# A change to a kernel

A Trainium2 kernel in raw Bass. Each change is traced through the code before it is run; then its result is given, and at the end why.

## The inputs

The reference program's inputs, by name, type and shape:

~~~text
x: float32 [4, 256, 256]
fside_BxS2xS2_0: float32 [4, 256, 256]
ctx_1024: float32 [4, 256, 128]
L0_attn_w_kv_a: float32 [256, 320]
L0_attn_q_a_gamma: float32 [192]
L0_attn_w_qb: float32 [192, 3072]
L0_attn_kv_a_gamma: float32 [64]
L0_attn_w_kvb: float32 [64, 4096]
L0_attn_w_o: float32 [2048, 256]
L0_ffn_router_w: float32 [32, 256]
L0_ffn_e_bias: float32 [32]
L0_ffn_W_gate: float32 [32, 256, 128]
L0_ffn_W_up: float32 [32, 256, 128]
L0_ffn_W_down: float32 [32, 128, 256]
L0_ffn_shared_gate: float32 [256, 256]
L0_ffn_shared_up: float32 [256, 256]
L0_ffn_shared_down: float32 [256, 256]
~~~

## The kernel

This version passes the check below. Parts that the changes do not touch are left out, as marked.

~~~python
from contextlib import ExitStack
import concourse.bass as bass
from concourse import mybir
ALU = mybir.AluOpType
ACT = mybir.ActivationFunctionType
AX = mybir.AxisListType
F32 = mybir.dt.float32
BF16 = mybir.dt.bfloat16
U32 = mybir.dt.uint32
P = 128
B, S, D = 4, 256, 256
NT = B * S // P
NJ = S // P
KD = D // P
NH, DN, DR, DV, QL, KL = 16, 128, 64, 128, 192, 64
DQK = KL + DR
# ... lines 17 to 22 stand in the diff
SLOTS = E * CAP
NS = SLOTS // P
XG = 4
NG_E = E // XG
XR = 64
NPAIR = E // 2
# ... lines 29 to 31 left out
MIXED = (5, 6, 7)
FINISH = ("combine", 0), ("mix", 5), ("combine", 1), ("mix", 6), ("combine", 2), ("combine", 3), ("mix", 7), (
    "combine", 4)
I = 128
WE = 2 * KD * I + D
NVEC = QL + KL + E
NFOLD = QL + 2 * KL + D
SM_SCALE = 1.0 / float(DN + DR) ** 0.5
# ... lines 40 to 52 stand in the diff
CROSS_AND_ROUTE = (
    ("x_stats", 0), ("x_norm", 2), ("x_T", 4), ("x_smooth", 2), ("x_scale", 1), ("x_back", 4),
    ("x_qscale", 1), ("x_round", 2), ("x_qT", 4), ("x_mm", 3), ("x_tanh", 1), ("x_gate", 1), ("x_smooth2", 2),
# ... lines 56 to 63 stand in the diff
FILL = (
    ("x_stats", ("r_groups", 2)), ("x_norm", ("r_best", 2)), ("x_T", ("r_choose", 2)),
# ... lines 66 to 74 left out
def plan():
# ... lines 76 to 83 stand in the diff
        places[at - 4].append(("ln1_stats", b))
        places[at - 2].append(("ln1_norm", b))
        for t in (2 * b, 2 * b + 1):
# ... lines 87 to 94 stand in the diff
        places[4 * NH * b + (WX_AT if b else WX_FIRST)].append(("wx", b))
        if b == B - 1:
            break
        at = 4 * NH * (b + 1) + Y_AT
# ... lines 99 to 105 left out
        for kind, gap in CROSS_AND_ROUTE:
            at += gap if b < B - 2 else min(gap, 3)
            if b == B - 2 and kind.startswith("scatter"):
                break
# ... lines 110 to 116 stand in the diff
            elif what == "scores":
                steps.append(("scores", hn))
            elif what == "norm" and hn >= 1:
                steps.append(("norm", hn - 1))
            elif what == "probsT" and hn >= 3:
# ... lines 122 to 131 stand in the diff
    steps += [("norm", NHU - 1), ("probsT", NHU - 3), ("y_first", 2 * b), ("probsT", NHU - 2),
              ("pv", NHU // 2 - 2), ("y_first", 2 * b + 1), ("probsT", NHU - 1)]
    steps += [step for step in left[:n] if step[0] != "r_logit"] + [("pv", NHU // 2 - 1), ("tail",)]
# ... lines 135 to 139 left out
    for kind, _ in CROSS_AND_ROUTE:
# ... lines 141 to 162 left out
    steps += [("gather", t) for t in range(NT) if t not in MIXED]
    steps += FINISH
    return steps
# ... lines 166 to 172 stand in the diff
    "s_gate": [("sg", 1)], "s_up": [("su", 1)], "s_down": [("sd", 1)],
# ... lines 174 to 176 left out
class Ring:
    def __init__(self, steps):
        self.at = {}
        filled, emptied, n = [0] * NBANK, [0] * NBANK, 0
        ring = list(range(NBANK))
        self.before_attention = None
        for step in steps:
            if step[0] == "attention":
# ... lines 185 to 201 stand in the diff
    y_dram = nc.dram_tensor("expert_out", (E * XR, D), F32, kind="Internal").ap()
    with ExitStack() as stack:
        def sb(name, shape, dt=F32):
            return stack.enter_context(nc.sbuf_tensor(name, shape, dt))
        def sem(name):
            return stack.enter_context(nc.semaphore(name))
        psum = stack.enter_context(nc.psum_tensor("psum", [P, NBANK, 512], F32))
        ps_pt = psum[:, BANK_PT, :]
        ps_o = psum[:, BANK_O, :]
        cst = sb("consts", [P, NCONST])
# ... lines 212 to 217 left out
        vec = sb("vectors", [P, NVEC])
        gam_q, gam_kv, bias_e = vec[:, 0:QL], vec[:, QL:QL + KL], vec[:, QL + KL:]
# ... lines 220 to 225 left out
        reg_b = sb("region_b", [P, 8192])
        reg_c = sb("region_c", [P, 4096])
        reg_g = sb("region_g", [P, 4096])
        reg_h = sb("region_h", [P, 4096])
# ... lines 230 to 242 stand in the diff
        def ybuf(g):
            o = (NS * D + g * 2 * D) % (NG_E * 2 * D)
            return reg_h[:, o:o + 2 * D]
# ... lines 246 to 254 left out
        def gate_up_of(e):
            return home(e)[:, 0:2 * KD * I].rearrange("p (k m) -> p k m", k=KD)
        def down_of(e):
# ... lines 258 to 264 stand in the diff
        act_s = reg_t[:, 1024:2048].rearrange("p (u k t) -> p u k t", u=2, k=2)
        th = reg_t[:, 2048:3072].rearrange("p (u q) -> p u q", u=4)
        hE = reg_r[:, 0:512].rearrange("p (u q) -> p u q", u=2)
        hET = reg_r[:, 512:1024].rearrange("p (u q) -> p u q", u=2)
        hn_f = reg_r[:, 0:512].rearrange("p (j d) -> p j d", j=NJ)
# ... lines 270 to 276 stand in the diff
        meta = reg_r[:, 1024 + NLATE:1024 + NLATE + 9 * NPAIR].rearrange("p (i m) -> p i m", i=NPAIR)
        wsel = reg_r[:, 1600:1600 + 5 * NPAIR].rearrange("p (m i) -> p m i", m=5)
        onehot = reg_b[:, 2048:8192].rearrange("p (i t) -> p i t", i=NPAIR)
        zeros = reg_g[:, 3584:4096]
        ssq = sb("sum_squares", [P, NT, 2])
# ... lines 282 to 289 stand in the diff
        stats = sb("bn_stats", [P, 2, 6])
        mv = sb("mean_var", [P, 3, NT, 2])
# ... lines 292 to 303 left out
        sc = sb("scores", [P, 3, NJ * E])
# ... lines 305 to 313 left out
        scat = sb("slot_scatter", [P, NT, TOPK], U32)
# ... lines 315 to 335 stand in the diff
        block = stack.enter_context(nc.Block())
        def c_(o, n):
            return cst[:, o:o + n]
        ident = c_(C_ID, P)
        masks = c_(C_MASK, 2 * P)
        def bank(item):
            return psum[:, ring.at[item][0], :]
        def wait_empty(eng, item):
            k, before, _, _ = ring.at[item]
            if before:
                eng.wait_ge(bank_emptied[k], before)
        def wait_filled(eng, item):
            k, _, filled, _ = ring.at[item]
            eng.wait_ge(bank_filled[k], filled)
        def wait_emptied(eng, item):
            k, _, _, after = ring.at[item]
            eng.wait_ge(bank_emptied[k], after)
        def fills(ins, item):
            ins.then_inc(bank_filled[ring.at[item][0]], 1)
        def empties(ins, item):
            ins.then_inc(bank_emptied[ring.at[item][0]], 1)
        step_no = {}
        for step in steps:
            kind = "ln" if step[0] in ("ln1_stats", "x_stats", "r_stats") else step[0]
            step_no[step] = sum(1 for k in step_no.values() if k[0] == kind), kind
# ... lines 361 to 386 stand in the diff
            sp.dma_start(cxT[:], ctx_t).then_inc(ld["cx"], 16)
            sp.dma_start(rwT[:], router_t).then_inc(ld["rw"], 16)
            sp.dma_start(shT[:], shared_t).then_inc(ld["sh"], 16)
            sp.wait_ge(sg["zeros_ready"], 1)
            xz = xp_dram.rearrange("(p a) d -> p (a d)", p=P)
# ... lines 392 to 409 stand in the diff
            sp.dma_start(late, consts[:, NCONST:NCONST + NLATE]).then_inc(ld["late"], 16)
            for b in range(B):
                sp.wait_ge(scattered[b], 16 * NJ * TOPK)
# ... lines 413 to 417 left out
            for side in range(2):
                sp.dma_start(meta[side * XR:side * XR + CAP], slots[side, :, :, W_TOK:]).then_inc(ld["meta"], 16)
            yv = y_dram.rearrange("(i p) d -> p i d", p=P)
            def store_outputs(i):
                wait_emptied(sp, ("dn", i))
                sp.dma_start(yv[:, 2 * i:2 * i + 2, :], ybuf(i).rearrange("p (i d) -> p i d", i=2)
                             ).then_inc(y_stored[i], 16)
            for e in range(NHOME, E):
                if (e - NHOME) % XG == 0:
                    wait_filled(sp, ("dn", (e - NHOME) // XG))
# ... lines 428 to 433 left out
            for i, (_, t) in enumerate(FINISH):
                sp.wait_ge(sg["combined"], i + 1)
                sp.dma_start(ov[:, t, :], xres[:, t, :]).then_inc(sg["out_stored"], 16)
            sp.wait_ge(sg["out_stored"], 16 * NT)
        @block.tensor
        def _(pe):
            def mm(out_, lhsT, rhs, first=True, last=True):
                return nc.tensor.matmul(out_, lhsT, rhs, start=first, stop=last)
# ... lines 442 to 445 left out
            def turn(out_, in_, idn=None):
                return nc.tensor.transpose(out_, in_, ident if idn is None else idn)
            def bf(item):
                return bank(item).bitcast(BF16)
            for step in steps:
                kind, a = step[0], step[1:]
                if kind == "setup":
                    pe.wait_ge(ld["consts"], 16)
                elif kind == "hT":
                    t, = a
                    pe.wait_ge(sg["h_ready"], nth("ln1_stats", t // NJ) + 1)
# ... lines 457 to 460 left out
                elif kind == "fused":
                    t, = a
                    if t == 0:
                        pe.wait_ge(ld["wkva"], 16)
# ... lines 465 to 470 left out
                elif kind == "latT":
                    t, = a
# ... lines 473 to 480 stand in the diff
                    wait_empty(pe, step)
                    for i in range(2):
# ... lines 483 to 514 stand in the diff
                    b, n = hn // NH, hn % NH
# ... lines 516 to 530 stand in the diff
                    if hn >= 1:
# ... lines 532 to 535 left out
                elif kind == "pv":
# ... lines 537 to 539 left out
                    if pr % 2 == 0 and pr:
# ... lines 541 to 550 stand in the diff
                    pe.wait_ge(sg["exp_done"], NHU)
                    pe.wait_ge(sg["probsT_copied"], NHU)
                    pe.wait_ge(sg["heads_copied"], NHU // GH)
# ... lines 554 to 566 left out
                elif kind == "x_T":
                    b, = a
                    item = ("xT", b)
                    pe.wait_ge(sg["h_ready"], nth("x_stats", b) + 1)
# ... lines 571 to 576 left out
                elif kind == "x_back":
                    b, = a
                    for item, src in ((("xs", b), xsT), (("ws", b), wsT)):
                        if item[0] == "xs":
                            wait_emptied(pe, ("xT", b))
                        else:
                            pe.wait_ge(sg["scaledT_w"], b + 1)
# ... lines 584 to 589 left out
                elif kind == "x_qT":
                    b, = a
                    item = ("xqT", b)
                    if b == 0:
                        pe.wait_ge(sg["consts_ready"], 1)
                    pe.wait_ge(sg["q_ready"], b + 1)
# ... lines 596 to 736 left out
                elif kind == "mix":
                    t, = a
                    pe.wait_ge(sg["onehot_ready"], NPAIR)
                    wait_emptied(pe, ("dn", NG_E - 1))
                    wait_empty(pe, step)
                    c0 = MIXED.index(t) * P
# ... lines 743 to 753 left out
                elif kind == "down":
# ... lines 755 to 758 left out
                    for pair in range(XG // 2):
                        for side in range(2):
                            e = g * XG + 2 * pair + side
                            c0 = pair * P + side * XR
# ... lines 763 to 766 left out
        def _(act):
            def copy(out_, in_, scale=1.0):
                return nc.scalar.activation(out_, in_, ACT.Copy, scale=scale)
            for step in steps:
                kind, a = step[0], step[1:]
                if kind == "hT":
                    t, = a
                    wait_filled(act, step)
                    if t >= 2:
                        wait_filled(act, ("fused", t - 2))
                    empties(copy(hT_f[:, t % 2, :], bank(step)[:, 0:256]), step)
                elif kind == "fused":
                    t, = a
                    wait_filled(act, step)
                    if t >= 1:
                        act.wait_ge(sg["squares_ready"], t)
                        act.wait_ge(sg["lat_ready"], t)
# ... lines 784 to 789 left out
                elif kind == "latT":
                    t, = a
# ... lines 792 to 817 stand in the diff
                    pr = probs[:, hn % 4, :]
# ... lines 819 to 822 left out
                elif kind == "probsT" and a[0] % 2 != PT_DVE:
# ... lines 824 to 827 left out
                    copy(probsT[:, hn % 4, :], ps_pt[:, 0:384]).then_inc(sg["probsT_copied"], 1)
# ... lines 829 to 839 left out
                elif kind == "x_scale":
                    b, = a
                    act.wait_ge(sg["smooth_ready"], b + 1)
# ... lines 843 to 848 left out
                elif kind == "x_qscale":
                    b, = a
                    act.wait_ge(sg["inv_ready"], b + 1)
# ... lines 852 to 868 left out
                elif kind == "x_tanh":
                    b, = a
                    wait_emptied(act, ("h1", b))
                    nc.scalar.activation(gu[:, 2, :], gu[:, 0, :], ACT.Tanh, scale=0.5).then_inc(sg["gate_tanh"], 1)
# ... lines 873 to 939 left out
        def _(dve):
# ... lines 941 to 959 left out
            for step in steps:
                kind, a = step[0], step[1:]
                if kind == "setup":
                    v.memset(zeros, 0.0).then_inc(sg["zeros_ready"], 1)
                    link(v.memset(ones_bf[:], 1.0))
                elif kind == "ln1_stats":
                    b, = a
                    dve.wait_ge(ld[f"x{b}"], 16)
                    ln_stats(0, b)
                elif kind == "ln1_norm":
# ... lines 970 to 974 left out
                    if b == 0:
                        dve.wait_ge(ld["consts"], 16)
                        v.tensor_copy(id_bf[:], ident)
                        v.tensor_copy(tri_bf[:], c_(C_TRI, P)).then_inc(sg["consts_ready"], 1)
                elif kind == "latents":
                    t, = a
                    if t == 0:
                        dve.wait_ge(ld["vec"], 16)
                    dve.wait_ge(sg["rms_ready"], t + 1)
# ... lines 984 to 992 stand in the diff
                    kp = fused_s[:, QL + KL:QL + KL + DR]
                    o = (t % NJ) * DR
                    v.tensor_tensor(kr[:, 0, :], kp, c_(C_COS + o, DR), ALU.mult)
# ... lines 996 to 1026 stand in the diff
                    link(v.reciprocal(rsum[:, hn, :], sums[:, hn, :]))
                    pr = probs[:, hn % 4, :]
# ... lines 1029 to 1031 left out
                elif kind == "scores":
                    hn, = a
                    dve.wait_ge(sg["scores_ready"], hn + 1)
# ... lines 1035 to 1042 left out
                elif kind == "probsT":
                    hn, = a
                    if hn % 2 == PT_DVE:
# ... lines 1046 to 1048 left out
                        v.tensor_copy(probsT[:, hn % 4, :], ps_pt[:, 0:384]).then_inc(sg["probsT_copied"], 1)
                elif kind == "y_add":
# ... lines 1051 to 1054 left out
                    if t == NT - 1:
                        v.memset(xpT[:, :, SLOTS:], 0.0).then_inc(sg["padding_ready"], 1)
                elif kind == "wx":
                    b, = a
                    if b == 0:
                        dve.wait_ge(ld["fs"], 16)
                        dve.wait_ge(ld["cx"], 16)
# ... lines 1062 to 1112 left out
                    v.tensor_scalar(qb[:], qa, ROUND, ROUND, ALU.add, ALU.subtract).then_inc(sg["q_ready"], 1)
# ... lines 1114 to 1287 left out
                    empties(v.scalar_tensor_tensor(es[:, 1, :], es[:, 0, :], 1.0, bank(("sg", b)),
                                                   ALU.add, ALU.mult), ("sg", b))
# ... lines 1290 to 1320 left out
                elif kind == "slot_weights":
                    dve.wait_ge(ld["late"], 16)
                    dve.wait_ge(ld["meta"], 32)
# ... lines 1324 to 1330 left out
                elif kind == "onehot":
                    i, = a
                    if i == 0:
                        wait_filled(dve, ("dn", (SLOTS_A + SLOTS_B - 1) // XG))
                    v.tensor_scalar(onehot[:, i, :], late[:, NPAIR:], meta[:, i, 0:1], wsel[:, TOPK, i:i + 1],
                                    ALU.is_equal, ALU.mult).then_inc(sg["onehot_ready"], 1)
# ... lines 1337 to 1342 left out
                elif kind == "combine":
# ... lines 1344 to 1347 left out
                    for k in range(TOPK):
                        n = (t % 2) * TOPK + k
                        dve.wait_ge(gathered[n], 16 * (t // 2 + 1))
                        ins = v.scalar_tensor_tensor(xres[:, t, :], gbuf[:, n, :], wtok[:, t, k:k + 1],
# ... lines 1352 to 1356 left out
        def _(pool):
# ... lines 1358 to 1363 left out
            for step in steps:
                kind, a = step[0], step[1:]
                if kind == "setup":
# ... lines 1367 to 1375 stand in the diff
                    tt = slice(NJ * b, NJ * (b + 1))
                    pool.wait_ge(sg["ln_stats"], nth(*step) + 1)
# ... lines 1378 to 1380 left out
                elif kind == "fused":
                    t, = a
                    pool.wait_ge(sg["squares_ready"], t + 1)
                    link(g.tensor_scalar(weps[:, t, :], ssq[:, t, :], EPS_RMS, None, ALU.add))
# ... lines 1385 to 1395 stand in the diff
                    g.tensor_tensor(sm[:, b, 4:6], sm[:, b, 2:4], pos_half[:].broadcast_to([P, 2]), ALU.pow
                                    ).then_inc(sg["smooth_root"], 1)
# ... lines 1398 to 1419 left out
                elif kind == "gather":
                    t, = a
                    if t == 0:
                        pool.wait_ge(sg["gather_ready"], B)
# ... lines 1424 to 1427 left out
                    for k in range(TOPK):
                        n = (t % 2) * TOPK + k
                        g.indirect_dma_start(
                            out=gbuf[:, n, :], out_offset=None, in_=y_dram,
                            in_offset=bass.IndirectOffsetOnAxis(ap=gath[:, t, k:k + 1], axis=0),
# ... lines 1433 to 1439 stand in the diff
    c[:, C_TRI:C_TRI + P] = i[:, None] < i[None, :]
    freq = (1.0 / np.float32(10000.0) ** (np.arange(0, DR, 2, dtype=np.float32) / np.float32(DR))).astype(np.float32)
    for j in range(NJ):
        angle = (np.arange(P, dtype=np.float32) + np.float32(j * P))[:, None] * freq[None, :]
        cos, sin = np.cos(angle).astype(np.float32), np.sin(angle).astype(np.float32)
# ... lines 1445 to 1456 stand in the diff
    f = {n: np.asarray(a) for n, a in inputs.items()}
    wqb = f["L0_attn_w_qb"].reshape(QL, NH, DN + DR)
    wkvb = f["L0_attn_w_kvb"].reshape(KL, NH, 2 * DN)
    wo = f["L0_attn_w_o"].reshape(NH, P, D)
    fold = np.concatenate([wqb[:, :, 0:DN].transpose(2, 1, 0), wkvb[:, :, 0:DN].transpose(2, 1, 0),
                           wkvb[:, :, DN:].transpose(2, 1, 0), wo.transpose(1, 0, 2)], 2)
    tiled = lambda a, k: a.reshape((k, P) + a.shape[1:]).swapaxes(0, 1)
    gate, up, down = (f["L0_ffn_W_" + n] for n in ("gate", "up", "down"))
# ... lines 1465 to 1483 stand in the diff
    import numpy as _np
# ... lines 1485 to 1490 left out
    for name, a in given.items():
        arrays[f"in_{name}_dram"] = a
        args.append(nc.dram_tensor(f"in_{name}_dram", a.shape, _mybir.dt.from_np(a.dtype), kind="ExternalInput").ap())
    args.append(nc.dram_tensor("out_0_dram", (B, S, D), F32, kind="ExternalOutput").ap())
# ... lines 1495 to 1497 left out
~~~

## The check

Each version is built for the chip and then run in the instruction-level simulator with its race detector on. The run must end, and the outputs must be finite and agree with the reference within bounds. A version can fail by a data race, a semaphore race, a deadlock, NaN or inf, wrong values, a read of memory that it has not written, or a refusal by the build. The simulator fills memory that was never written with NaN and refuses most reads of bytes that still belong to an earlier tile.

## Change 1, to the kernel above

~~~diff
--- before.py
+++ after.py
@@ -17,6 +17,7 @@
 HC = 4
 GH = 4
 NHU = B * NH
+NCH = NHU // HC
 E, TOPK, NG, TKG = 32, 4, 8, 3
 EG = E // NG
 CAP = 40
@@ -40,13 +41,15 @@
 EPS_LN, EPS_RMS, EPS_Q, QMAX = 1e-5, 1e-6, 1e-6, 127.0
 ROUND = 12582912.0
 NOSLOT = 4096.0
-BANK_S, BANK_PT, BANK_O, BANK_Q, BANK_W = 0, 2, 3, 4, 5
+BANK_S, BANK_PT, BANK_O, BANK_R, BANK_W = 0, 2, 3, 4, 5
 NBANK = 8
 PT_DVE = 0
 C_ID, C_MASK, C_TRI, C_COS, C_SIN, C_I32, C_I8, C_SLOT0 = 0, 128, 384, 512, 640, 768, 800, 808
 C_TOKEN = 840
 NCONST = C_TOKEN + NT
+NROPE = 3 * S
 C_EXPERT, C_MIXED = NCONST, NCONST + NPAIR
+C_ROPE = C_MIXED + 128 * len(MIXED)
 NLATE = NPAIR + len(MIXED) * P
 SLOTS_A, SLOTS_B, SLOTS_C = 9, 10, 5
 NHOME = SLOTS_A + SLOTS_B + SLOTS_C
@@ -56,8 +59,8 @@
     ("x_scale2", 1), ("x_back2", 4), ("x_qscale2", 1), ("x_round2", 2), ("x_qT2", 4), ("x_mm2", 3),
     ("r_stats", 1), ("r_norm", 2), ("r_T", 4), ("r_logit", 3), ("r_groups", 1), ("r_best", 0),
     ("r_choose", 1), ("r_weights", 2), ("r_pos", 4), ("r_slots", 1)) + tuple((f"scatter{i}", 4) for i in range(NJ * TOPK))
-EVEN_SLOT = ("scores", 0, "norm", 1, "q", "probsT", 2, "qT", 3)
-ODD_SLOT = ("norm", "scores", "rope", 0, "probsT", 1, "pv", 2, 3)
+EVEN_SLOT = ("scores", 0, "norm", 1, "q_rope", "probsT", "rope", "q_latent", 2, 3)
+ODD_SLOT = ("norm", "scores", 0, "probsT", 1, "pv", 2, 3)
 Y_AT, WX_AT, WX_FIRST = 19, 55, 11
 PREP_AT = (4, 0), (5, 3), (6, 10), (7, 13)
 FRONT_AT, FRONT_GAPS, FRONT_NEXT = (6, 36, 50), (0, 2, 5, 8), 4
@@ -76,8 +79,7 @@
     places = [[] for _ in range(4 * NHU + 200)]
     steps = [("setup",), ("ln1_stats", 0), ("ln1_norm", 0), ("hT", 0), ("hT", 1), ("fused", 0), ("fused", 1),
              ("latents", 0), ("latents", 1), ("prepM", 0), ("latT", 0), ("prepM", 1), ("latT", 1),
-             ("q", 0, 0), ("rope", 0, 0), ("q", 1, 0), ("rope", 1, 0), ("prepM", 2), ("prepM", 3),
-             ("qT", 0, 0), ("qT", 1, 0), ("q", 0, 1), ("rope", 0, 1)]
+             ("q_rope", 0), ("rope", 0), ("q_latent", 0), ("prepM", 2), ("prepM", 3)]
     for p, at in PREP_AT:
         places[at].append(("prepM", p))
     for b, at in zip((1, 2, 3), FRONT_AT):
@@ -87,8 +89,6 @@
             for kind, gap in zip(("hT", "fused", "latents", "latT"), FRONT_GAPS):
                 places[at + gap].append((kind, t))
             at += FRONT_NEXT
-    units = [(NJ * b + j, c) for b in range(B) for c in range(NH // HC) for j in range(NJ)]
-    ahead = 3
     def late(kind, b):
         return ("scatter", b, int(kind[7:])) if kind.startswith("scatter") else (kind, b)
     for b in range(B):
@@ -110,7 +110,7 @@
             places[at].append(late(kind, b))
     steps += [("attention",)]
     for hn in range(NHU):
-        u = hn // 2 + ahead
+        u = hn // HC + 1
         for what in ODD_SLOT if hn % 2 else EVEN_SLOT:
             if what in (0, 1, 2, 3):
                 steps += places[4 * hn + what]
@@ -122,10 +122,8 @@
                 steps.append(("probsT", hn - 3))
             elif what == "pv" and hn >= 5:
                 steps.append(("pv", (hn - 5) // 2))
-            elif what in ("q", "rope") and u < len(units):
-                steps.append((what,) + units[u])
-            elif what == "qT" and u <= len(units):
-                steps.append(("qT",) + units[u - 1])
+            elif what in ("q_rope", "rope", "q_latent") and hn % HC < 2 and u < NCH:
+                steps.append((what, u))
     b = B - 1
     left = [step for place in places[4 * NHU:] for step in place]
     n = left.index(("r_groups", b - 1)) if ("r_groups", b - 1) in left else 0
@@ -166,7 +164,7 @@
 ITEMS = {
     "hT": [("hT", 1)], "fused": [("fused", 1)], "latT": [("latT", 1)],
     "prepM": [("prepM", 1)],
-    "q": [("q", 1)], "qT": [("qT", 1)], "y_first": [("y", 1)],
+    "q_rope": [("q_rope", 1), ("q_latent", 1)], "y_first": [("y", 1)],
     "x_T": [("xT", 1)], "x_back": [("xs", 1), ("ws", 1)], "x_qT": [("xqT", 1), ("xb", 1)],
     "x_mm": [("h1", 1)], "x_back2": [("as", 1)], "x_qT2": [("aqT", 1), ("wb", 1)], "x_mm2": [("h2", 1)],
     "r_T": [("h3T", 1)], "r_logit": [("logit", 1)], "r_pos": [("pos", 1)],
@@ -185,17 +183,17 @@
                 self.before_attention = list(emptied)
                 ring = list(range(BANK_W, NBANK))
             elif step[0] == "tail":
-                ring = list(range(NBANK))
+                ring, n = list(range(NBANK)), 0
             for name, empties in ITEMS.get(step[0], []):
-                if name == "q" and self.before_attention:
-                    k = BANK_Q
+                if name == "q_rope" and self.before_attention:
+                    k = BANK_R
                 else:
                     k = ring[n % len(ring)]
                     n += 1
                 self.at[(name,) + step[1:]] = (k, emptied[k], filled[k] + 1, emptied[k] + empties)
                 filled[k] += 1
                 emptied[k] += empties
-def decoder_layer(nc, x, w_kv_a, vectors, fold, rope0, rope1, fside_t, ctx_t, router_t, shared_t, experts, consts, out):
+def decoder_layer(nc, x, w_kv_a, vectors, fold, rope0, rope1, rope_t, fside_t, ctx_t, router_t, shared_t, experts, consts, out):
     steps = plan()
     ring = Ring(steps)
     xp_dram = nc.dram_tensor("expert_rows", (SLOTS, XW), F32, kind="Internal").ap()
@@ -230,13 +228,18 @@
         def folded(h):
             c, o = h // HC, (h % HC) * NFOLD
             return reg_b[:, o:o + NFOLD] if c == NH // HC - 1 else reg_a[:, c * HC * NFOLD + o:c * HC * NFOLD + o + NFOLD]
-        qT = reg_b[:, 4096:6144].rearrange("p (c h t) -> p c h t", c=2, h=HC)
+        tables = reg_b[:, 2304:3072]
+        cos_t = tables[:, 0:S].rearrange("p (o t) -> p o t", o=1).broadcast_to([P, 2, S])
+        sin_t = tables[:, S:].rearrange("p (o t) -> p o t", o=2)
+        qT = reg_b[:, 3072:5120].rearrange("p (c h t) -> p c h t", c=2, h=HC)
+        kT2 = reg_b[:, 5120:6144].rearrange("p (b m) -> p b m", b=B)
+        rp = reg_b[:, 6144:7168].rearrange("p (u o t) -> p u o t", u=2, o=2)
+        rx = reg_b[:, 7168:8192].rearrange("p (u o t) -> p u o t", u=2, o=2)
         wf0 = reg_c[:, 0:2048].rearrange("p (c m) -> p c m", c=NH // HC)
-        wf1 = reg_c[:, 2048:4096].rearrange("p (c m) -> p c m", c=NH // HC)
+        wf1 = reg_c[:, 2048:3072].rearrange("p (c m) -> p c m", c=NH // HC)
         oT = reg_g[:, :].rearrange("p (b i t) -> p b i t", b=2, i=NH // 2)
         xpT = reg_g[:, 0:KD * (SLOTS + XR - CAP)].rearrange("p (k s) -> p k s", k=KD)
-        kv = reg_h[:, 0:1024].rearrange("p (t m) -> p t m", t=NT)
-        kT = reg_h[:, 1024:2048].rearrange("p (b m) -> p b m", b=B)
+        kT = reg_h[:, 0:1024].rearrange("p (b m) -> p b m", b=B)
         qn0 = reg_h[:, 2048:3072].rearrange("p (t m) -> p t m", t=NT)
         qn1 = reg_h[:, 3072:4096].rearrange("p (t m) -> p t m", t=NT)
         rows = reg_h[:, 0:NS * D].rearrange("p (i d) -> p i d", i=NS)
@@ -258,7 +261,6 @@
             return home(e)[:, 2 * KD * I:WE]
         reg_t = sb("region_t", [P, 3072])
         reg_r = sb("region_r", [P, 2048])
-        wkva = reg_b[:, 6144:6784].rearrange("p (k n) -> p k n", k=KD)
         probs = reg_t[:, 0:1536].rearrange("p (u q) -> p u q", u=4)
         probsT = reg_t[:, 1536:3072].rearrange("p (u q) -> p u q", u=4)
         es = reg_t[:, 0:1024].rearrange("p (u q) -> p u q", u=2)
@@ -270,7 +272,7 @@
         hT_f = reg_r[:, 512:1024].rearrange("p (i m) -> p i m", i=2)
         fused_s = reg_r[:, 1024:1344]
         sq = reg_r[:, 1408:1664]
-        qn = reg_r[:, 1664:1664 + 2 * QL].rearrange("p (i m) -> p i m", i=2)
+        qn = reg_c[:, 3072:3072 + 2 * (QL + KL)].rearrange("p (i m) -> p i m", i=2)
         qa = reg_r[:, 0:1024].rearrange("p (i d) -> p i d", i=4)
         gu = reg_r[:, 1024:2048].rearrange("p (i d) -> p i d", i=4)
         late = reg_r[:, 1024:1024 + NLATE]
@@ -282,8 +284,8 @@
         rrms = sb("rrms", [P, NT, 2])
         weps = sb("rms_eps", [P, NT, 2])
         kr = sb("k_rope_tmp", [P, 2, DR])
-        qs = sb("q_chunk", [P, 2, HC * DQK])
-        qr = sb("q_rope_tmp", [P, 2, HC * DR])
+        wkva = sb("w_kv_a", [P, KD, QL + KL + DR])
+        kv = sb("kv", [P, NT, DR + KL + DR])
         nmax = sb("neg_max", [P, NHU, 2])
         sums = sb("prob_sums", [P, NHU, NJ])
         rsum = sb("prob_rsums", [P, NHU, NJ])
@@ -315,21 +317,22 @@
         gath = sb("slot_gather", [P, NT, TOPK], U32)
         wtok = sb("token_weights", [P, NT, TOPK])
         gbuf = reg_b[:, 0:2048].rearrange("p (n d) -> p n d", n=8)
-        ld = {k: sem("ld_" + k) for k in ("consts", "x0", "x1", "x2", "x3", "wkva", "vec", "fs", "cx", "rw", "sh", "late", "meta")}
+        ld = {k: sem("ld_" + k) for k in ("consts", "x0", "x1", "x2", "x3", "wkva", "vec", "fs", "cx", "rw", "sh", "late", "meta", "tables")}
         ld_fold = [sem(f"ld_fold{c}") for c in range(NH // HC)]
         ld_rope_cols = sem("ld_rope_cols")
         ld_experts = [sem(f"ld_experts{g}") for g in range(E // XG)]
         ld_rows = [sem(f"ld_rows{i}") for i in range(NS // 2)]
         bank_filled = [sem(f"bank_filled{k}") for k in range(NBANK)]
         bank_emptied = [sem(f"bank_emptied{k}") for k in range(NBANK)]
-        names = """consts_ready halves_ready zeros_ready tail_rows_zero padding_ready meta_zeroed onehot_ready
+        names = """consts_ready halves_ready zeros_ready padding_ready meta_zeroed onehot_ready
             ln_stats ln_rstd h_ready squares_ready rms_ready lat_ready
             scores_ready max_ready exp_done probs_normed probsT_done probsT_copied heads_done heads_copied
-            rope_parts rope_added ratio_ready smooth_root smooth_ready scaledT_w inv_ready q_ready gate_tanh
+            rope_added ratio_ready smooth_root smooth_ready scaledT_w inv_ready q_ready gate_tanh
             ratio2_ready smooth_root2 smooth_ready2 scaledT_a scaledT_c inv2_ready q2_ready
             chosen_ready weights_ready slots_ready gather_ready shared_tanh xp_zeroed expert_tanh combined out_stored
             dve_chain pool_chain""".split()
         sg = {n: sem(n) for n in names}
+        rope_moved = [[sem(f"rope_moved{i}_{h}") for h in range(HC)] for i in range(2)]
         scattered = [sem(f"scattered{b}") for b in range(B)]
         y_stored = [sem(f"y_stored{g}") for g in range(NG_E)]
         gathered = [sem(f"gathered{i}") for i in range(8)]
@@ -361,26 +364,36 @@
             step_no[step] = (kind, step_no[step][0])
         def nth(*step):
             return step_no[step][1]
-        q_order = [step for step in steps if step[0] == "qT"]
         @block.sync
         def _(sp):
             def load_expert(e):
                 sp.dma_start(home(e), experts[:, e]).then_inc(ld_experts[e // XG], 16)
+            def move_rope(u):
+                sp.wait_ge(sg["rope_added"], u + 1)
+                if u >= 2:
+                    sp.wait_ge(sg["scores_ready"], HC * (u - 1))
+                for h in range(HC):
+                    for half in range(2):
+                        o = (KL if h % 2 == 0 else 0) + half * DR // 2
+                        sp.dma_start(qT[o:o + DR // 2, u % 2, h, :], rp[h * DR // 2:(h + 1) * DR // 2, u % 2, half, :]
+                                     ).then_inc(rope_moved[u % 2][h], 16)
             def load_fold(c):
                 n = HC * NFOLD
                 dst = reg_b[:, 0:n] if c == NH // HC - 1 else reg_a[:, c * n:(c + 1) * n]
                 sp.dma_start(dst, fold[:, c]).then_inc(ld_fold[c], 16)
             sp.dma_start(xres[:, 0:2, :], x[:, 0:2]).then_inc(ld["x0"], 16)
             sp.dma_start(cst[:], consts[:, 0:NCONST]).then_inc(ld["consts"], 16)
-            sp.dma_start(wkva, w_kv_a).then_inc(ld["wkva"], 16)
+            sp.dma_start(wkva[:], w_kv_a).then_inc(ld["wkva"], 16)
             sp.dma_start(vec[:], vectors).then_inc(ld["vec"], 16)
             load_fold(0)
             sp.dma_start(wf0[:, :, HC * KL:], rope0).then_inc(ld_rope_cols, 16)
-            sp.dma_start(wf1[0:KL, :, HC * KL:], rope1).then_inc(ld_rope_cols, 16)
+            sp.dma_start(wf1[0:KL], rope1).then_inc(ld_rope_cols, 16)
+            sp.dma_start(tables, rope_t).then_inc(ld["tables"], 16)
             load_fold(1)
             sp.dma_start(xres[:, 2:4, :], x[:, 2:4]).then_inc(ld["x1"], 16)
             load_fold(2)
             load_fold(3)
+            move_rope(0)
             sp.dma_start(xres[:, 4:6, :], x[:, 4:6]).then_inc(ld["x2"], 16)
             sp.dma_start(xres[:, 6:8, :], x[:, 6:8]).then_inc(ld["x3"], 16)
             sp.dma_start(fsT[:], fside_t).then_inc(ld["fs"], 16)
@@ -392,18 +405,21 @@
             n = SLOTS * XW // P // NZ
             for i in range(NZ):
                 sp.dma_start(xz[:, n * i:n * (i + 1)], zeros[:, 0:n]).then_inc(sg["xp_zeroed"], 16)
+            move_rope(1)
             for p in range(NH // 2):
                 wait_emptied(sp, ("prepM", p))
-            for e in range(SLOTS_A + 5):
+            early = list(range(SLOTS_A + 3))
+            for u in range(2, NCH):
+                move_rope(u)
+                if early:
+                    load_expert(early.pop(0))
+            for e in early:
                 load_expert(e)
-            wait_filled(sp, ("fused", NT - 1))
-            for e in range(SLOTS_A + 8, SLOTS_A + SLOTS_B):
-                load_expert(e)
-            wait_filled(sp, q_order[-1])
+            wait_filled(sp, ("q_latent", NCH - 1))
             for e in range(SLOTS_A + SLOTS_B, NHOME):
                 load_expert(e)
             sp.wait_ge(sg["scores_ready"], NHU)
-            for e in range(SLOTS_A + 5, SLOTS_A + 8):
+            for e in range(SLOTS_A + 3, SLOTS_A + SLOTS_B):
                 load_expert(e)
             wait_emptied(sp, ("h2", B - 1))
             sp.wait_ge(sg["meta_zeroed"], 1)
@@ -473,8 +489,9 @@
                     pe.wait_ge(sg["lat_ready"], t + 1)
                     wait_empty(pe, step)
                     turn(bank(step)[:, 0:P], qn[:, t % 2, 0:P])
-                    turn(bank(step)[:, P:2 * P], kv[:, t, :])
-                    fills(turn(bank(step)[0:64, 2 * P:3 * P], qn[:, t % 2, P:QL]), step)
+                    turn(bank(step)[:, P:2 * P], kv[:, t, DR:])
+                    turn(bank(step)[:, 3 * P:4 * P], kv[:, t, 0:KL + DR])
+                    fills(turn(bank(step)[:, 2 * P:3 * P], qn[:, t % 2, P:QL + KL]), step)
                 elif kind == "prepM":
                     p, = a
                     pe.wait_ge(ld_fold[2 * p // HC], 16)
@@ -483,32 +500,38 @@
                         w = folded(2 * p + i)
                         wkT = w[:, QL:QL + KL]
                         mm_halves(bank(step)[:, i * KL:(i + 1) * KL], w[:, 0:P], wkT)
-                        mm(bank(step)[0:64, 128 + i * KL:128 + (i + 1) * KL], w[:, P:QL], wkT)
+                        mm(bank(step)[KL:P, 128 + i * KL:128 + (i + 1) * KL], w[:, P:QL], wkT)
                     for i in range(2):
                         w = folded(2 * p + i)
                         last = mm(bank(step)[i * KL:(i + 1) * KL, 256:512], w[:, QL + KL:QL + 2 * KL], w[:, QL + 2 * KL:])
                     fills(last, step)
-                elif kind == "q":
-                    t, c = a
-                    if t < NJ:
+                elif kind == "q_rope":
+                    u, = a
+                    b, c = u // (NH // HC), u % (NH // HC)
+                    if b == 0:
                         for p in range(HC * c // 2, HC * (c + 1) // 2):
                             wait_emptied(pe, ("prepM", p))
                         pe.wait_ge(ld_rope_cols, 32)
-                    if nth(*step) == 0:
-                        pe.wait_ge(sg["tail_rows_zero"], 2)
-                    wait_emptied(pe, ("latT", t))
+                    for j in range(NJ):
+                        wait_emptied(pe, ("latT", NJ * b + j))
+                    lat = ("q_latent", u)
                     wait_empty(pe, step)
-                    mm(bank(step), qn0[:, t, :], wf0[:, c, :], True, False)
-                    fills(mm(bank(step), qn1[:, t, :], wf1[:, c, :], False, True), step)
-                elif kind == "qT":
-                    u = nth(*step)
-                    pe.wait_ge(sg["rope_added"], u + 1)
-                    wait_empty(pe, step)
-                    for i in range(HC):
-                        last = turn(bank(step)[:, i * P:(i + 1) * P], qs[:, u % 2, i * P:(i + 1) * P])
-                    fills(last, step)
+                    wait_empty(pe, lat)
+                    q0 = qn0[:, NJ * b:NJ * (b + 1), :].rearrange("p j t -> p (j t)")
+                    q1 = qn1[:, NJ * b:NJ * (b + 1), :].rearrange("p j t -> p (j t)")
+                    for i, o in enumerate((bank(step), bank(lat))):
+                        for side in range(2):
+                            m0 = (1 - i) * HC * KL + side * P
+                            mm(o[:, side * S:(side + 1) * S], wf0[:, c, m0:m0 + P], q0, side == 0, False)
+                    for side in range(2):
+                        m = slice(side * P, (side + 1) * P)
+                        for i, item in enumerate((step, lat)):
+                            r = slice(i * KL, (i + 1) * KL)
+                            last = mm(bank(item)[:, side * S:(side + 1) * S], wf1[r, c, m], q1[r], False, side == 1)
+                            if side == 1:
+                                fills(last, item)
                 elif kind == "attention":
-                    for k in range(BANK_Q):
+                    for k in range(BANK_R):
                         pe.wait_ge(bank_emptied[k], ring.before_attention[k])
                 elif kind == "scores":
                     hn, = a
@@ -516,15 +539,17 @@
                     if n == 0:
                         for j in range(NJ):
                             wait_emptied(pe, ("latT", NJ * b + j))
-                    if n % HC == 0:
-                        for j in range(NJ):
-                            wait_emptied(pe, ("qT", NJ * b + j, n // HC))
+                    u = hn // HC
+                    if n % HC < 2:
+                        wait_emptied(pe, ("q_latent", u))
+                    pe.wait_ge(rope_moved[u % 2][n % HC], 32 * (u // 2 + 1))
                     if hn >= 2:
                         pe.wait_ge(sg["max_ready"], hn - 1)
                     o = psum[:, BANK_S + hn % 2, :]
                     q = qT[:, (hn // HC) % 2, n % HC, :]
-                    mm(o[:, 0:P], q[:, 0:P], kT[:, b, 0:P])
-                    mm(o[:, P:3 * P], q[:, P:2 * P], kT[:, b, :]).then_inc(sg["scores_ready"], 1)
+                    k = kT if n % 2 == 0 else kT2
+                    mm(o[:, 0:P], q[:, 0:P], k[:, b, 0:P])
+                    mm(o[:, P:3 * P], q[:, P:2 * P], k[:, b, :]).then_inc(sg["scores_ready"], 1)
                 elif kind == "probsT":
                     hn, = a
                     pe.wait_ge(sg["probs_normed"], hn + 1)
@@ -541,10 +566,10 @@
                         pe.wait_ge(sg["heads_copied"], pr // 2)
                     c0 = (pr % 2) * S
                     for i in range(2):
-                        mm(ps_o[i * KL:(i + 1) * KL, c0:c0 + S], kv[:, 2 * b, 0:KL],
+                        mm(ps_o[i * KL:(i + 1) * KL, c0:c0 + S], kv[:, 2 * b, DR:DR + KL],
                            probsT[:, (2 * pr + i) % 4, 0:2 * P], True, False)
                     for i in range(2):
-                        last = mm(ps_o[i * KL:(i + 1) * KL, c0 + P:c0 + S], kv[:, 2 * b + 1, 0:KL],
+                        last = mm(ps_o[i * KL:(i + 1) * KL, c0 + P:c0 + S], kv[:, 2 * b + 1, DR:DR + KL],
                                   probsT[:, (2 * pr + i) % 4, 2 * P:3 * P], False, True)
                     last.then_inc(sg["heads_done"], 1)
                 elif kind == "tail":
@@ -792,26 +817,17 @@
                     wait_filled(act, step)
                     copy(qn0[:, t, :], bank(step)[:, 0:P])
                     copy(kT[:, t // 2, (t % 2) * P:(t % 2 + 1) * P], bank(step)[:, P:2 * P])
-                    empties(copy(qn1[0:KL, t, :], bank(step)[0:64, 2 * P:3 * P]), step)
-                elif kind == "q":
-                    t, c = a
-                    u = nth(*step)
+                    copy(kT2[:, t // 2, (t % 2) * P:(t % 2 + 1) * P], bank(step)[:, 3 * P:4 * P])
+                    empties(copy(qn1[:, t, :], bank(step)[:, 2 * P:3 * P]), step)
+                elif kind == "q_latent":
+                    u, = a
                     wait_filled(act, step)
                     if u >= 2:
-                        wait_filled(act, q_order[u - 2])
-                    if u >= 2:
-                        act.wait_ge(sg["rope_added"], u - 1)
-                    empties(copy(qs[:, u % 2].rearrange("p (h two x) -> p two h x", h=HC, two=2),
-                                 bank(step).rearrange("p (two h x) -> p two h x", two=2, h=HC), SM_SCALE), step)
-                elif kind == "qT":
-                    t, c = a
-                    b = t // NJ
-                    wait_filled(act, step)
-                    C = (NH // HC) * b + c
-                    if C >= 2:
-                        act.wait_ge(sg["scores_ready"], HC * (C - 1))
-                    empties(copy(qT[:, C % 2, :, (t % 2) * P:(t % 2 + 1) * P],
-                                 bank(step).rearrange("p (h m) -> p h m", h=HC)), step)
+                        act.wait_ge(sg["scores_ready"], HC * (u - 1))
+                    for side in range(2):
+                        r = slice(side * KL, (side + 1) * KL)
+                        last = copy(qT[r, u % 2, side::2, :], bank(step)[r].rearrange("p (h t) -> p h t", h=2), SM_SCALE)
+                    empties(last, step)
                 elif kind == "scores":
                     hn, = a
                     act.wait_ge(sg["max_ready"], hn + 1)
@@ -984,9 +1000,11 @@
                     wait_emptied(dve, ("fused", t))
                     if t >= 2:
                         wait_filled(dve, ("latT", t - 2))
-                    v.scalar_tensor_tensor(qn[:, t % 2, :], fused_s[:, 0:QL], rrms[:, t, 0:1], gam_q,
+                    v.scalar_tensor_tensor(qn[:, t % 2, 0:QL], fused_s[:, 0:QL], rrms[:, t, 0:1], gam_q,
                                            ALU.mult, ALU.mult)
-                    v.scalar_tensor_tensor(kv[:, t, 0:KL], fused_s[:, QL:QL + KL], rrms[:, t, 1:2], gam_kv,
+                    v.scalar_tensor_tensor(qn[:, t % 2, QL:], fused_s[:, P:QL], rrms[:, t, 0:1], gam_q[:, P:QL],
+                                           ALU.mult, ALU.mult)
+                    v.scalar_tensor_tensor(kv[:, t, DR:DR + KL], fused_s[:, QL:QL + KL], rrms[:, t, 1:2], gam_kv,
                                            ALU.mult, ALU.mult)
                     if t >= 1:
                         dve.wait_ge(sg["lat_ready"], t)
@@ -996,31 +1014,28 @@
                     link(v.tensor_tensor(kr[:, 1, :].rearrange("p (two x) -> p two x", two=2)[:, ::-1, :],
                                          kp.rearrange("p (two x) -> p two x", two=2),
                                          c_(C_SIN + o, DR).rearrange("p (two x) -> p two x", two=2), ALU.mult))
-                    v.tensor_tensor(kv[:, t, KL:], kr[:, 0, :], kr[:, 1, :], ALU.add).then_inc(sg["lat_ready"], 1)
+                    v.tensor_tensor(kv[:, t, 0:DR], kr[:, 0, :], kr[:, 1, :], ALU.add)
+                    v.tensor_tensor(kv[:, t, DR + KL:], kr[:, 0, :], kr[:, 1, :], ALU.add).then_inc(sg["lat_ready"], 1)
                 elif kind == "prepM":
                     p, = a
                     wait_filled(dve, step)
                     pb = bank(step)
                     o = (p % 2) * 2 * KL
                     v.tensor_copy(wf0[:, p // 2, o:o + 2 * KL], pb[:, 0:128])
-                    v.tensor_copy(wf1[0:KL, p // 2, o:o + 2 * KL], pb[0:64, 128:256])
+                    v.tensor_copy(wf1[KL:P, p // 2, o:o + 2 * KL], pb[KL:P, 128:256])
                     empties(v.tensor_copy(w_mo[:, p, :], pb[:, 256:512]), step)
                 elif kind == "rope":
-                    t, c = a
-                    u = nth(*step)
-                    wait_emptied(dve, ("q",) + a)
+                    u, = a
+                    item = ("q_rope", u)
+                    if u == 0:
+                        dve.wait_ge(ld["tables"], 16)
+                    wait_filled(dve, item)
                     if u >= 2:
-                        dve.wait_ge(sg["rope_added"], u - 1)
-                    o = (t % NJ) * DR
-                    qp = qs[:, u % 2].rearrange("p (h m) -> p h m", h=HC)[:, :, KL:]
-                    v.tensor_tensor(
-                        qr[:, u % 2].rearrange("p (h two x) -> p h two x", h=HC, two=2)[:, :, ::-1, :],
-                        qp.rearrange("p h (two x) -> p h two x", two=2),
-                        c_(C_SIN + o, DR).rearrange("p (o two x) -> p o two x", o=1, two=2
-                                                    ).broadcast_to([P, HC, 2, DR // 2]), ALU.mult)
-                    v.tensor_tensor(qp, qp,
-                                    c_(C_COS + o, DR).rearrange("p (o x) -> p o x", o=1).broadcast_to([P, HC, DR]),
-                                    ALU.mult).then_inc(sg["rope_parts"], 1)
+                        for h in range(HC):
+                            dve.wait_ge(rope_moved[u % 2][h], 32 * (u // 2))
+                    q = bank(item).rearrange("p (o t) -> p o t", o=2)
+                    v.tensor_tensor(rx[:, u % 2, ::-1, :], q, sin_t, ALU.mult)
+                    empties(v.tensor_tensor(rp[:, u % 2], q, cos_t, ALU.mult), item)
                 elif kind == "norm":
                     hn, = a
                     dve.wait_ge(sg["exp_done"], hn + 1)
@@ -1367,9 +1382,6 @@
                     g.memset(neg_half[:], -0.5).then_inc(sg["halves_ready"], 1)
                     g.memset(pos_half[:], 0.5).then_inc(sg["halves_ready"], 1)
                     pool.wait_ge(sg["halves_ready"], 2)
-                    g.memset(reg_c[KL:P, 2048:4096], 0.0).then_inc(sg["tail_rows_zero"], 1)
-                    g.memset(reg_h[KL:P, 3072:4096], 0.0).then_inc(sg["tail_rows_zero"], 1)
-                    pool.wait_ge(sg["tail_rows_zero"], 2)
                 elif kind in ("ln1_stats", "x_stats", "r_stats"):
                     b, = a
                     tag = ("ln1_stats", "x_stats", "r_stats").index(kind)
@@ -1385,11 +1397,9 @@
                     g.tensor_tensor(rrms[:, t, :], weps[:, t, :], neg_half[:].broadcast_to([P, 2]), ALU.pow
                                     ).then_inc(sg["rms_ready"], 1)
                 elif kind == "rope":
-                    u = nth(*step)
-                    pool.wait_ge(sg["rope_parts"], u + 1)
-                    qp = qs[:, u % 2].rearrange("p (h m) -> p h m", h=HC)[:, :, KL:]
-                    g.tensor_tensor(qp, qp, qr[:, u % 2].rearrange("p (h x) -> p h x", h=HC), ALU.add
-                                    ).then_inc(sg["rope_added"], 1)
+                    u, = a
+                    wait_emptied(pool, ("q_rope", u))
+                    g.tensor_tensor(rp[:, u % 2], rp[:, u % 2], rx[:, u % 2], ALU.add).then_inc(sg["rope_added"], 1)
                 elif kind == "x_T":
                     b, = a
                     pool.wait_ge(sg["ratio_ready"], b + 1)
@@ -1433,7 +1443,7 @@
                             bounds_check=E * XR - 1, oob_is_err=False).then_inc(gathered[n], 16)
 def shape_constants():
     import numpy as np
-    c = np.zeros((P, NCONST + NLATE), np.float32)
+    c = np.zeros((P, NCONST + NLATE + NROPE), np.float32)
     i = np.arange(P)
     c[:, C_ID:C_ID + P] = np.eye(P)
     c[:, C_MASK + P:C_MASK + 2 * P] = np.where(i[None, :] > i[:, None], -1e30, 0.0)
@@ -1445,12 +1455,15 @@
         o = j * DR
         c[:, C_COS + o:C_COS + o + DR] = np.concatenate([cos, cos], 1)
         c[:, C_SIN + o:C_SIN + o + DR] = np.concatenate([sin, -sin], 1)
+    angle = (np.arange(S, dtype=np.float32)[None, :] * freq[:, None]).astype(np.float32)
+    cos, sin = (np.tile(f(angle).astype(np.float32) * np.float32(SM_SCALE), (HC, 1)) for f in (np.cos, np.sin))
+    c[:, C_ROPE:] = np.concatenate([cos, sin, -sin], 1)
     c[:, C_I32:C_I32 + E] = np.arange(E)
     c[:, C_I8:C_I8 + NG] = np.arange(NG)
     c[:, C_SLOT0:C_SLOT0 + E] = np.arange(E) * CAP
     c[:, C_TOKEN:C_TOKEN + NT] = np.arange(NT)[None, :] * P + i[:, None]
     c[:, C_EXPERT:C_EXPERT + NPAIR] = 2 * np.arange(NPAIR)[None, :] + i[:, None] // XR
-    c[:, C_MIXED:] = np.concatenate([np.arange(t * P, (t + 1) * P) for t in MIXED])
+    c[:, C_MIXED:C_ROPE] = np.concatenate([np.arange(t * P, (t + 1) * P) for t in MIXED])
     return c
 def laid_out(inputs):
     import numpy as np
@@ -1465,19 +1478,22 @@
     gate_up = np.concatenate([gate, up], 2).reshape(E, KD, P, 2 * I).transpose(2, 0, 1, 3).reshape(P, E, 2 * KD * I)
     shared = [tiled(f["L0_ffn_shared_" + n].T, KD) for n in ("gate", "up", "down")]
     vectors = np.concatenate([f["L0_attn_q_a_gamma"], f["L0_attn_kv_a_gamma"], f["L0_ffn_e_bias"]])
+    rope = wqb[:, :, DN:].reshape(QL, NH // HC, HC, 2, DR // 2).swapaxes(2, 3).reshape(QL, NH // HC, HC * DR)
+    c = shape_constants()
     given = {
         "x": tiled(f["x"].reshape(B * S, D), NT),
         "w_kv_a": tiled(f["L0_attn_w_kv_a"], KD),
         "vectors": np.broadcast_to(vectors[None], (P, NVEC)),
         "fold": fold.reshape(P, NH // HC, HC * NFOLD),
-        "rope0": wqb[0:P, :, DN:].reshape(P, NH // HC, HC * DR),
-        "rope1": wqb[P:, :, DN:].reshape(KL, NH // HC, HC * DR),
+        "rope0": rope[0:P],
+        "rope1": rope[P:],
+        "rope_t": c[:, C_ROPE:],
         "fside_t": f["fside_BxS2xS2_0"].reshape(B, D, KD, P).transpose(3, 0, 2, 1).reshape(P, B, 2 * D),
         "ctx_t": f["ctx_1024"].transpose(2, 0, 1),
         "router_t": tiled(f["L0_ffn_router_w"].T, KD),
         "shared_t": np.stack(shared, 1),
         "experts": np.concatenate([gate_up, down.transpose(1, 0, 2)], 2),
-        "consts": shape_constants(),
+        "consts": c[:, 0:C_ROPE],
     }
     return {n: np.ascontiguousarray(a) for n, a in given.items()}
 def kernel(**inputs):
~~~

### Trace

1. Hunks in order.
 - Constants: NCH = 64/4 = 16, NROPE = 768, C_ROPE, BANK_Q renamed BANK_R (4).
 - Slots and plan: one `q_rope`/`rope`/`q_latent` triple per four heads.
 - ITEMS and Ring: `q_rope` takes two items, and `n` is reset at "tail".
 - Buffers: tables, qT, kT2, rp and rx in reg_b; wf1 shrinks; qn goes to reg_c; kv and wkva become tensors; qs and qr go.
 - Semaphores: ld tables and rope_moved[2][4] added; rope_parts and tail_rows_zero removed.
 - SP: `move_rope`, expert loads reordered.
 - PE: latT, prepM, q_rope, scores, pv. ACT: latT, q_latent. DVE: latents, prepM, rope. Pool: memsets gone, rope add.
 - Host: rope tables, rope columns permuted.

2. reg_b columns: NFOLD = 192+128+256 = 576, so fold 3 uses 0:2304. tables take 2304:3072 (768), qT 3072:5120 (2·4·256), kT2 5120:6144 (4·256), rp 6144:7168, rx 7168:8192. They are disjoint and fit. In reg_c, wf0 0:2048, wf1 2048:3072 (4·256), qn 3072:3584. In reg_h, kT 0:1024 and qn0 from 2048 do not meet.

3. SBUF growth: qs (1024) and qr (512) go, wkva (640) and kv (1536) come: +640 words, 2560 B. The total cannot be formed, because several tensors are in lines left out. Semaphores rise by seven; the visible lists come to about 123 of 256 on the core, of which some are reserved.

4. Do expert loads overwrite live data? WE = 768, so A holds 9·768 = 6912 = three folds. `home` is left out; the sizes suggest B starts at reg_b 0. `early` is experts 0..11; 9..11 land in reg_b 0:2304, exactly fold 3, after `wait_emptied(sp, ("prepM", p))` for all eight. Experts 12..18 reach 7680, over tables, qT, kT2, rp and rx, after `scores_ready` 64. The last scores follow rope_moved, which follows rope_added 16, which follows the DVE table reads. Experts 19..23 in reg_c follow the fill of `("q_latent", 15)`, the last matmul of that step, which reads wf0 and wf1. latT 7 read qn before that on PE. All are ordered.

5. Column order of q_rope. Host columns are half·128 + h·32 + x. For i=0, m0 = 256+side·128, so side is the half and the output partition is h·32+x. `rope1` fills wf1[0:64], used with q1[0:64]. For i=1, m0 = side·128: partitions 0:64 hold head 2·side and 64:128 head 2·side+1, with wf1[64:128] from prepM and q1[64:128]. Are those qn1 rows written? `qn[:, t % 2, QL:]` repeats columns P:QL, the transpose covers P:QL+KL = 128 columns, and ACT copies all 128 partitions. The removed zero memset leaves nothing unwritten.

6. prepM now writes `bank(step)[KL:P, 128...]`, and DVE copies `pb[KL:P, 128:256]` into wf1[KL:P]; same partitions, M = 64, column start 64, legal.

7. Written bits in q_rope: the side 0 matmul starts and clears the bank's bits, then sets columns 0:256. Side 1 has start False and finds clear bits, so it overwrites. Both K=64 matmuls then add. This is the Trainium skill's PSUM idiom of one first_mm with disjoint columns. Could row tiles collide in one bank? Bank R gets only rows 0:64 after K=128, the latent bank only rows 64:128 after K=128; K=128 shares rows with either. The two small row tiles never write one bank.

8. Rope arithmetic: tables are cos, sin, -sin. `rx[:, u % 2, ::-1, :]` puts q_half0·sin into half 1 and -q_half1·sin into half 0; rp = q·cos; Pool adds. That matches the key's [sin, -sin] with swap. The angle is (32,256) tiled four times, matching h·32+x, and columns are positions j·128+p, matching qn0 rearranged. SM_SCALE is in the tables and in the latent copy, once each. One DVE input is PSUM, the other SBUF; Pool touches only SBUF.

9. qT assembly: even h: latent rows 0:64 (`side::2`, side 0), rope at 64 + half·32. Odd h: latent 64:128, rope at half·32. kT is the transpose of kv[DR:] = latent, rope; kT2 of kv[0:128] = rope, latent. `n % 2` picks them correctly. pv reads DR:DR+KL, the latent.

10. Waits on qT and rp. move_rope(0) waits rope_added 1; each rope_moved[0][h] gets 32. Scores 0..3 wait 32. move_rope(2) waits rope_added 3 and scores_ready 4, so heads 0..3 are read; heads 8..11 wait 64. u=15: scores_ready 56, heads 60..63 wait 32·8 = 256. The two DMAs of one semaphore are awaited only in sum, and u+2 cannot begin until u's sum has been seen. DVE rope(2) waits 32 on all four before rewriting rp and rx; that also implies Pool's add is complete. ACT waits the same scores count before writing latent rows. Scores await q_latent's emptied count at heads 0 and 1, and later heads follow on PE.

11. Can SP stall something it must later supply? Before move_rope(0) come consts, wkva, vec, fold 0..3, x0, x1, tables and rope columns, among them all that rope(0) needs. The prepM waits end with place 13 (hn=3), whose heads use move_rope(0). Head 4 needs move_rope(1), already issued. rope(2) is at hn=4, and its move serves head 8. No cycle.

12. Steps emit at hn%4 = 0 only, since ODD_SLOT lacks them. q_rope(3) at hn=8 needs prepM 6,7 (hn 2,3). q_rope(4) at hn=12 needs latT 3 at place 18 (hn 4). q_rope(12) at hn=44 needs latT 7 at place 62 (hn 15). The latent bank is held only until the q_latent step, which awaits scores_ready 4(u-1), already issued on PE.

13. The tail reset gives banks 0..4 first. The tail waits for exp_done, probsT_copied and heads_copied; bank 4 is awaited through its counts. Could later items wait on banks 5..7 held by y? y_add's exact place is left out; five free banks come first, so the printed lines show no cycle.

14. DVE latents: kr rewriting still waits lat_ready t, and the inc sits on the second add after the first on a strict FIFO queue. qn reuse waits latT t-2 filled. consts is cut at C_ROPE = NCONST+16+384 = NCONST+NLATE, so `late` still fits. Argument order places rope_t after rope1 in both lists.

15. No fault is found. The riskiest new access is the DMA into qT beside ACT's latent copies; `sp.wait_ge(sg["scores_ready"], HC * (u - 1))` and PE's `rope_moved` wait close it. What remains open is SBUF space and the unseen ring steps. The forecast is a pass.

Verdict before the run: it passes the check (chance of passing: 80 in 100).

### Result

The version passed the check.

## Why change 1 passed

A near version failed with a data race:

~~~text
PsumBankConflict: PSUM bank conflict (core 0): PE WRITE(psum) and the earlier PE WRITE(psum) both use PSUM bank 0, partitions 0-31, and nothing orders them: the earlier instruction is PE instruction #37 and engine PE is only synchronized with PE instructions through #32. PSUM collision: two Tensor Engine matmuls from different row tiles (stationary operands at SBUF partitions 0 and 64, tiling mode 64x128) write the same PSUM bank quadrant (partitions 0-127 and 0-127) without ordering. The PE array runs different row tiles of one tiling mode concurrently; on trn2 this is NRT error 1004 (PSUM_COLLISION) at 4 or more fp32 columns per matmul and silently wrong sums at 1-2 columns.
[cut]
~~~

From that version to this one (the hunks that bear on the fault; 3 others are left out):

~~~diff
--- before.py
+++ after.py
@@ -388,6 +388,5 @@
             load_fold(0)
             sp.dma_start(wf0[:, :, HC * KL:], rope0).then_inc(ld_rope_cols, 16)
-            for side in range(2):
-                sp.dma_start(wf1[side * KL:(side + 1) * KL, :, 2 * KL:], rope1[side]).then_inc(ld_rope_cols, 16)
+            sp.dma_start(wf1[0:KL], rope1).then_inc(ld_rope_cols, 16)
             sp.dma_start(tables, rope_t).then_inc(ld["tables"], 16)
             load_fold(1)
@@ -502,5 +501,5 @@
                         wkT = w[:, QL:QL + KL]
                         mm_halves(bank(step)[:, i * KL:(i + 1) * KL], w[:, 0:P], wkT)
-                        mm(bank(step)[0:64, 128 + i * KL:128 + (i + 1) * KL], w[:, P:QL], wkT)
+                        mm(bank(step)[KL:P, 128 + i * KL:128 + (i + 1) * KL], w[:, P:QL], wkT)
                     for i in range(2):
                         w = folded(2 * p + i)
@@ -525,10 +524,11 @@
                             m0 = (1 - i) * HC * KL + side * P
                             mm(o[:, side * S:(side + 1) * S], wf0[:, c, m0:m0 + P], q0, side == 0, False)
-                    for i, item in enumerate((step, lat)):
-                        m0 = (1 - i) * P
-                        for side in range(2):
-                            last = mm(bank(item)[:, side * S:(side + 1) * S], wf1[side * KL:(side + 1) * KL, c, m0:m0 + P],
-                                      q1[side * KL:(side + 1) * KL], False, side == 1)
-                        fills(last, item)
+                    for side in range(2):
+                        m = slice(side * P, (side + 1) * P)
+                        for i, item in enumerate((step, lat)):
+                            r = slice(i * KL, (i + 1) * KL)
+                            last = mm(bank(item)[:, side * S:(side + 1) * S], wf1[r, c, m], q1[r], False, side == 1)
+                            if side == 1:
+                                fills(last, item)
                 elif kind == "attention":
                     for k in range(BANK_R):
@@ -1023,6 +1023,5 @@
                     o = (p % 2) * 2 * KL
                     v.tensor_copy(wf0[:, p // 2, o:o + 2 * KL], pb[:, 0:128])
-                    r = slice((p % 2) * KL, (p % 2 + 1) * KL)
-                    v.tensor_copy(wf1[r, p // 2, 0:2 * KL], pb[0:64, 128:256])
+                    v.tensor_copy(wf1[KL:P, p // 2, o:o + 2 * KL], pb[KL:P, 128:256])
                     empties(v.tensor_copy(w_mo[:, p, :], pb[:, 256:512]), step)
                 elif kind == "rope":
@@ -1488,5 +1487,5 @@
         "fold": fold.reshape(P, NH // HC, HC * NFOLD),
         "rope0": rope[0:P],
-        "rope1": rope[P:].reshape(KL, NH // HC, 2, P).transpose(2, 0, 1, 3),
+        "rope1": rope[P:],
         "rope_t": c[:, C_ROPE:],
         "fside_t": f["fside_BxS2xS2_0"].reshape(B, D, KD, P).transpose(3, 0, 2, 1).reshape(P, B, 2 * D),
~~~

The easiest place to break is the four K=64 matmuls that finish each `q_rope` step. `r = slice(i * KL, (i + 1) * KL)` ties the row tile to the bank: the `q_rope` bank receives only SBUF rows 0:64 and the `q_latent` bank only rows 64:128. Alternating between the two row tiles is harmless because they write different banks. The K=128 matmuls before them span all rows.

The near version took rows `side * KL:(side + 1) * KL` for each side and put both sides in `bank(item)`. Two row tiles thus wrote all 128 partitions of one bank, in columns 0:256 and 256:512. Disjoint columns did not help. The message names the operands at SBUF partitions 0 and 64, mode 64x128, bank 0. Counting the printed prelude, `hT`, `fused`, `prepM` and `latT` take banks 0 to 7, so `("q_rope", 0)` lands in bank 0. The pair is likely its two final matmuls; the message does not name the source line.

The rule comes from the message and from the Trainium skill's PSUM page: different row tiles must not access one bank concurrently. The `prepM` write to `pb[KL:P, 128:256]`, its copy to `wf1[KL:P, ...]` and the unsplit `rope1` put both K=64 weights on the rows this scheme needs.

On a chip. No chip run of this version is shown, and a pass in the simulator leaves that open.

The trace in hindsight. The forecast was right. Step 7 decided it: it asked whether row tiles could collide in one bank and closed it with the correct row sets for the two banks. One count is false: step 3, "the visible lists come to about 123 of 256", is 122, namely 48 for loads and banks, 46 names, and 28 for `rope_moved`, `scattered`, `y_stored` and `gathered`. The pass settles step 3's open SBUF total and step 13's doubt about the banks after the tail, as far as the build and simulator go. Step 4 rested on a guess about `home`, and step 13 on the left-out place of `y_add`.

To carry over. When a K=128 contraction is split into K=64 matmuls at SBUF partitions 0 and 64, list the row tile and PSUM bank of each, adjacent or not: different row tiles of one tiling mode that would write the same bank quadrant need different banks or an ordering, even when their columns are disjoint.
